# A change to a kernel

A Trainium2 kernel in raw Bass. Each change is traced through the code before it is run; then its result is given, and at the end why.

## The inputs

From the reference program:

~~~python
kernel_name = 'mk_decoder_postln_d2_seqx_r4_3f0a8c'
~~~

The reference program's inputs, by name, type and shape:

~~~text
x: float32 [8, 256, 512]
ctx_1024: float32 [8, 256, 256]
fside_BxSx2_0: float32 [8, 256, 2]
mask_BxS2_bf1: bool [8, 256]
L0_attn_Wq: float32 [2048, 512]
L0_attn_Wkv: float32 [256, 512]
L0_attn_Wkvh: float32 [32, 512]
L0_attn_Wg: float32 [32, 512]
L0_attn_Wout: float32 [512, 2048]
L0_xattn_Wq: float32 [512, 512]
L0_xattn_Wkv: float32 [256, 1024]
L0_xattn_Wout: float32 [512, 512]
L0_xattn_bout: float32 [512]
L0_ffn_gate_w: float32 [8, 512]
L0_ffn_w_up: float32 [1408, 512]
L0_ffn_w_gate: float32 [1408, 512]
L0_ffn_w_down: float32 [512, 1408]
L0_ffn_up_A: float32 [8, 16, 512]
L0_ffn_up_B: float32 [8, 1408, 16]
L0_ffn_gate_A: float32 [8, 16, 512]
L0_ffn_gate_B: float32 [8, 1408, 16]
L0_ffn_down_A: float32 [8, 16, 1408]
L0_ffn_down_B: float32 [8, 512, 16]
L1_attn_Wq: float32 [512, 512]
L1_attn_Wk: float32 [512, 128]
L1_attn_Wv: float32 [512, 128]
L1_attn_Wo: float32 [512, 512]
L1_attn_bo: float32 [512]
L1_xattn_Wq: float32 [512, 2048]
L1_xattn_Wk: float32 [256, 1024]
L1_xattn_Wv: float32 [256, 1024]
L1_xattn_Wo: float32 [2048, 512]
L1_ffn_w1: float32 [2048, 512]
L1_ffn_g1: float32 [512]
L1_ffn_w2: float32 [2048, 512]
L1_ffn_g2: float32 [512]
L1_ffn_w3: float32 [512, 2048]
L1_ffn_g3: float32 [2048]
~~~

## The kernel

This version passes the check below. Parts that the changes do not touch are left out, as marked.

~~~python
from contextlib import ExitStack
import numpy as np
import concourse.bass as bass
from concourse import mybir
F32 = mybir.dt.float32
F16 = mybir.dt.float16
BF16 = mybir.dt.bfloat16
U8 = mybir.dt.uint8
U32 = mybir.dt.uint32
ALU = mybir.AluOpType
ACT = mybir.ActivationFunctionType
X_AXIS = mybir.AxisListType.X
P = 128
B = 8
N = 256
NT = N // P
E = 512
# ... lines 18 to 30 left out
def after(eng, counter, b, n):
    handle, value = counter.count(b, n)
    if value:
        eng.wait_ge(handle, value)
class Steps:
    def __init__(self, eng, counter, b):
        self.eng, self.counter, self.b, self.n = eng, counter, b, 0
    def done(self, ins):
        ins.then_inc(self.counter.handle, 1)
        self.n += 1
        after(self.eng, self.counter, self.b, self.n)
# ... lines 42 to 76 left out
def load_and_split(nc, sc, G, pieces):
    flat = []
    for src, hi, lo in pieces:
# ... lines 80 to 83 left out
        for k0 in range(0, k, step):
            for c0 in range(0, n, width):
                at = (slice(None), slice(k0, min(k, k0 + step)), slice(c0, c0 + width))
                flat.append((src[at], hi[at], lo[at], p, at[1].stop - k0, width))
# ... lines 88 to 91 left out
    with nc.Block() as block:
# ... lines 93 to 101 left out
        def _(act):
            for i, (src, hi, lo, p, k, n) in enumerate(flat):
                act.wait_ge(landed[i % NSTAGE], 16 * (i // NSTAGE + 1))
                act.copy(hi, staged(i, p, k, n)).then_inc(hi_done, 1)
# ... lines 106 to 110 left out
class Feed:
# ... lines 112 to 129 left out
    def has_landed(self, eng, i):
        eng.wait_ge(self.landed[i % self.ring], 16 * (i // self.ring + 1))
    def high(self, act, n):
        for i in range(self.high_at, self.high_at + n):
            kind, src, hi, lo = self.items[i]
            if kind == "split":
                self.has_landed(act, i)
                act.copy(hi, self.staged(i)).then_inc(self.high_done, 1)
            elif kind == "sign":
# ... lines 139 to 144 left out
    def low(self, dve, n):
        for i in range(self.low_at, self.low_at + n):
# ... lines 147 to 152 left out
            elif kind == "split":
                dve.wait_ge(self.high_done, self.highs[i])
                last = dve.tensor_tensor(lo, raw, hi, ALU.subtract)
            elif kind == "sign":
# ... lines 157 to 167 left out
def split_pieces(src, hi, lo, k, n):
    K, M = src.shape[1], src.shape[2]
    out = []
    for c in range(0, M, n):
        for k0 in range(0, K, k):
            at = (slice(None), slice(k0, k0 + k), slice(c, c + n))
# ... lines 174 to 183 left out
def x_high(act, b, s, xT, banks):
    for n in range(NT if b < B else 0):
        after(act, s.x_turned, b, n + 1)
        act.copy(xT[0][:, :, n * P:(n + 1) * P], banks[n][:, :].rearrange("p (k t) -> p k t", k=KE))\
# ... lines 188 to 198 left out
def add_and_norm(dve, s, b, n, y, y_ready, G, steps, scale=None):
    add_and_measure(dve, s, b, n, y, y_ready, G, steps, scale)
    normalize(dve, s, b, n, G)
def add_and_measure(dve, s, b, n, y, y_ready, G, steps, scale=None):
# ... lines 203 to 227 left out
def attn0(nc, G, W):
    H, D = 16, 128
    QC = 4
    HC = H // QC
    NPB = 3
# ... lines 233 to 235 left out
    TURN_Q, TURN_P, PV, WO, NORM = 2, 2, 3, 5, 21
    FIRST, LAST = AT_X[0], (B - 1) * H + NORM + 3
    with Scope(nc, "a0", G.low) as sc:
# ... lines 239 to 267 left out
        prob = sc.sb("prob", [P, NPB, NT, N], F32)
# ... lines 269 to 271 left out
        pT = [sc.sb(f"pT{i}", [P, 2, NT, N], F16) for i in range(2)]
        S, O, Y = G.psS[0], G.psO[0], G.psP
# ... lines 274 to 319 left out
        with nc.Block() as block:
# ... lines 321 to 326 left out
            def _(pool):
# ... lines 328 to 347 left out
                def weigh(a):
                    r = a % NPB
                    pool.wait_ge(s.i_ready, a + 1)
                    pool.tensor_tensor(prob[:, r, 0, 0:P], prob[:, r, 0, 0:P], inv[:, r, 0:1].broadcast_to([P, P]),
                                       ALU.mult)
                    pool.tensor_tensor(prob[:, r, 1, :], prob[:, r, 1, :], inv[:, r, 1:2].broadcast_to([P, N]), ALU.mult)\
# ... lines 354 to 368 left out
            def _(pe):
# ... lines 370 to 388 left out
                def turn_p(a):
                    key = ("p", *divmod(a, H))
                    T, pr = turn_bank(key), prob[:, a % NPB, :, :]
# ... lines 392 to 441 left out
                def scores(a):
# ... lines 443 to 448 left out
                    for n in range(NT):
                        w = (n + 1) * P
                        three(pe, S[:, n * N:n * N + w], qT[0][:, h, n * P:(n + 1) * P], qT[1][:, h, n * P:(n + 1) * P],
                              kT[0][:, h, 0:w], kT[1][:, h, 0:w], True, False)
                        last = pe.matmul(S[:, n * N + w - P:n * N + w], G.ident_b[:, :], G.causal[:, :],
                                         start=False, stop=True, skip_group_check=True)
                    last.then_inc(s.s_ready, 1)
                def pv(a):
# ... lines 457 to 460 left out
                    for m in range(NT):
                        cols = slice(m * P, N)
                        last = three(pe, O[:, cols], v[0][:, b % 2, m, :], v[1][:, b % 2, m, :],
                                     pT[0][:, a % 2, m, cols], pT[1][:, a % 2, m, cols], m == 0, m == NT - 1)
# ... lines 465 to 475 left out
                for t in range(FIRST, LAST):
# ... lines 477 to 497 left out
                    if head(t, PV) is not None:
                        pv(head(t, PV))
            @block.scalar
            def _(act):
                def turned(key, out):
                    act.wait_ge(s.t_ready, turn_no[key] + 1)
                    act.copy(out, turn_bank(key)[:, :].rearrange("p (k t) -> p k t", k=HC)).then_inc(s.t_hi, 1)
                def hi_p(a):
# ... lines 506 to 510 left out
                    for m in range(NT):
                        last = act.mul(pT[0][:, a % 2, m, m * P:N], T[:, m * N + m * P:(m + 1) * N],
                                       kvh_t[:, b % 2, m, H + h:H + h + 1])
                    last.then_inc(s.t_hi, 1)
                def expo(a):
# ... lines 516 to 519 left out
                    act.activation(prob[:, r, 0, 0:P], S[:, 0:P], ACT.Exp, bias=negmax[:, r, 0:1],
                                   accum_out=sums[:, r, 0:1])
                    act.activation(prob[:, r, 1, :], S[:, N:2 * N], ACT.Exp, bias=negmax[:, r, 1:2],
                                   accum_out=sums[:, r, 1:2]).then_inc(s.e_ready, 1)
                def hi_o(a):
                    act.wait_ge(s.o_ready, a + 1)
                    act.copy(oT[0][:, a % H, :], O[:, 0:N]).then_inc(s.o_hi, 1)
# ... lines 527 to 529 left out
                for t in range(FIRST, LAST):
# ... lines 531 to 543 left out
                    for b, n in due(t, AT_X):
                        ps = made(("x", b, n))
                        act.copy(xT[0][:, b % 2, :, n * P:(n + 1) * P], ps[:, :].rearrange("p (k t) -> p k t", k=KE))\
                            .then_inc(s.x_hi, 1)
                    for b, _ in due(t, (AT_KV,)):
                        ps = made(("kv", b, 0))[:, :].rearrange("p (n d) -> p n d", n=NT)
                        act.copy(v[0][:, b % 2, :, :], ps[:, :, D:2 * D]).then_inc(s.v_hi, 1)
# ... lines 551 to 559 left out
                    if head(t, PV) is not None:
                        hi_o(head(t, PV))
            @block.vector
            def _(dve):
# ... lines 564 to 574 left out
                def rowmax(a):
# ... lines 576 to 579 left out
                    dve.tensor_reduce(negmax[:, r, 0:1], S[:, 0:P], X_AXIS, ALU.max, negate=True)
                    dve.tensor_reduce(negmax[:, r, 1:2], S[:, N:2 * N], X_AXIS, ALU.max, negate=True)\
# ... lines 582 to 587 left out
                def lo_p(a):
# ... lines 589 to 591 left out
                    for m in range(NT):
                        last = dve.scalar_tensor_tensor(pT[1][:, r, m, m * P:N], T[:, m * N + m * P:(m + 1) * N],
                                                        kvh_t[:, b % 2, m, H + h:H + h + 1], pT[0][:, r, m, m * P:N],
# ... lines 595 to 640 left out
                for t in range(FIRST, LAST):
# ... lines 642 to 687 left out
                    if head(t, PV) is not None:
                        lo_o(head(t, PV))
# ... lines 690 to 701 left out
        @block.sync
        def _(sp):
            sp.dma_start(pos[:, :, :], W["fside"].rearrange("b (n p) a -> p (b n) a", p=P)).then_inc(landed, 16)
        @block.vector
        def _(dve):
            count = 0
            dve.wait_ge(landed, 16)
            for j in range(4):
                out = ang[:, 0, :, :].rearrange("p t (a j) -> p t a j", a=2)[:, :, :, j]
                last = dve.tensor_scalar(out, pos[:, :, :], float(np.float32(10000.0) ** np.float32(-j / 4)), None,
                                         ALU.mult)
            def then(ins):
                nonlocal count
                count += 1
                ins.then_inc(step, 1)
                dve.wait_ge(step, count)
            then(last)
            then(dve.tensor_scalar(ang[:, 1, :, :], ang[:, 0, :, :], float(np.pi / 2), None, ALU.add))
            then(dve.tensor_scalar(turns[:, :, :, :], ang[:, :, :, :], float(1 / (2 * np.pi)), ROUND, ALU.mult, ALU.add))
            then(dve.tensor_scalar(turns[:, :, :, :], turns[:, :, :, :], ROUND, None, ALU.subtract))
            then(dve.scalar_tensor_tensor(ang[:, :, :, :].rearrange("p a t j -> p (a t j)"),
                                          turns[:, :, :, :].rearrange("p a t j -> p (a t j)"), -TWO_PI_HI,
                                          ang[:, :, :, :].rearrange("p a t j -> p (a t j)"), ALU.mult, ALU.add))
            then(dve.scalar_tensor_tensor(ang[:, :, :, :].rearrange("p a t j -> p (a t j)"),
                                          turns[:, :, :, :].rearrange("p a t j -> p (a t j)"), -TWO_PI_LO,
                                          ang[:, :, :, :].rearrange("p a t j -> p (a t j)"), ALU.mult, ALU.add))
            then(dve.tensor_scalar(ang[:, :, :, :], ang[:, :, :, :], float(np.float32(3.1415925)),
                                   float(np.float32(-3.1415925)), ALU.min, ALU.max))
            dve.wait_ge(sin_done, 1)
            for which, scale in ((0, 0.25), (1, 1.0)):
                t = rope[:, which, :, 0:B * NT, :].rearrange("p a t (j e) -> p a t j e", e=2)
                for e in range(2):
                    dve.tensor_scalar(t[:, 0, :, :, e], trig[:, 1, :, :], scale, None, ALU.mult)
                    dve.tensor_scalar(t[:, 1, :, :, e], trig[:, 0, :, :], scale * (2 * e - 1), None, ALU.mult)
        @block.scalar
        def _(act):
            act.wait_ge(step, 7)
            act.activation(trig[:, :, :, :], ang[:, :, :, :], ACT.Sin).then_inc(sin_done, 1)
def small_attention(nc, G, W, tag, H, D, KVH, causal, from_ctx, wq_dram, wkv_dram, wo_dram, bias_dram, at, w=None, fed=None):
    GD = 4 * D
    HB = P // GD
    QB, KB = H // HB, KVH // HB
    KW = KVH * D
    VW = D + 1
# ... lines 746 to 752 stand in the diff
    SHIFT = 1024.0
    SCALE = float(1.0 / np.sqrt(D))
    KSRC = KC if from_ctx else KE
    KH = H if HB > 1 else KVH
    with Scope(nc, tag, G.low) as sc:
        bias = sc.sb("bias", [P, E], F32)
        if w is not None:
            wq, wkv, wo = w.wq, w.wkv, w.wo
        else:
            wq = [sc.sb(f"wq{i}", [P, KE, E], F16) for i in range(2)]
            wkv = [sc.sb(f"wkv{i}", [P, KSRC, 2 * KW], F16) for i in range(2)]
            wo = [sc.sb(f"wo{i}", [P, KE, E], F16) for i in range(2)]
            pieces = [(kt_view(wq_dram), wq[0][:, :, :], wq[1][:, :, :]),
                      (kt_view(wkv_dram), wkv[0][:, :, :], wkv[1][:, :, :]),
                      (kt_view(wo_dram), wo[0][:, :, :], wo[1][:, :, :])]
        if from_ctx:
            cT = [sc.sb(f"cT{i}", [P, KC, B * N], F16) for i in range(2)]
            pieces.append((kt_view(W["ctxT"]), cT[0][:, :, :], cT[1][:, :, :]))
            rope = sc.sb("rope", [P, 2, 2, B * NT, D], F32)
        if w is None:
            load_and_split(nc, sc, G, pieces)
        if from_ctx:
            xattn0_tables(nc, sc, G, W, rope)
        xT = [sc.sb(f"xT{i}", [P, KE, N], F16) for i in range(2)]
        oT = [sc.sb(f"oT{i}", [P, KE, N], F16) for i in range(2)]
        qS = sc.sb("qS", [P, 2, QB, N], F16)
        kS = sc.sb("kS", [P, 2, KH, N], F16)
        q_stack = sc.sb("q_stack", [P, 2, NT, H, 4, D], F16)
        k_stack = sc.sb("k_stack", [P, NT, KVH, 4, D], F16)
        v_ones = [sc.sb(f"v_ones{i}", [P, NV, NT, KVH, VW], F16) for i in range(2)]
        part = sc.sb("part", [P, 2, 2, E], F32) if from_ctx else None
        prob = sc.sb("prob", [P, NPX, EW], F32)
        pT = [sc.sb(f"pT{i}", [P, NPH, EW], F16) for i in range(2)]
        peak = sc.sb("peak", [P, H, PIECES], F32)
        shift = sc.sb("shift", [P, 1], F32)
        inv = sc.sb("inv", [P, NT, GH], F32)
        o_rows = sc.sb("o_rows", [P, NT, E], F32)
        feed = Feed(sc, "feed", sc.sb("feed", [P, 4, 1024], F32), fed) if fed else None
        SB, ST, OB, PB = G.psS, G.psT, G.psO, G.psP
        s = Names()
        s.bank_ready, s.bank_act, s.bank_dve = sc.sem("bank_ready"), sc.sem("bank_act"), sc.sem("bank_dve")
        s.hi_done, s.v_done = sc.sem("hi_done"), sc.sem("v_done")
        s.s_ready, s.m_done, s.slot_done = sc.sem("s_ready"), sc.sem("m_done"), sc.sem("slot_done")
        s.st_ready, s.e_done, s.pv_done, s.rows_done = (
            sc.sem("st_ready"), sc.sem("e_done"), sc.sem("pv_done"), sc.sem("rows_done"))
        s.rot_parts, s.rot_ready, s.rot_hi = sc.sem("rot_parts"), sc.sem("rot_ready"), sc.sem("rot_hi")
        s.slot_clear, s.stack_ready, s.inv_ready = sc.sem("slot_clear"), sc.sem("stack_ready"), sc.sem("inv_ready")
        s.r_biased, s.chain, s.var_ready, s.rstd_ready, s.x_done = (
            sc.sem("r_biased"), sc.sem("chain"), sc.sem("var_ready"), sc.sem("rstd_ready"), sc.sem("x_done"))
        s.p_hi_act, s.p_lo = sc.sem("p_hi_act"), sc.sem("p_lo")
        s.zeroed, s.landed = sc.sem("zeroed"), sc.sem("bias_landed")
        kv_kinds = (("k", 0), ("k", 1), ("v", 0), ("v", 1)) if from_ctx else (("kv", 0), ("kv", 1))
        sk_uses = [(kind, n, b0, min(8, nb)) for kind, n, nb in
                   (("k", 0, KB), ("k", 1, KB), ("q", 0, QB), ("q", 1, QB)) for b0 in range(0, nb, 8)]
        assert len(sk_uses) == len(at["sk"])
        FIRST, LAST = -H, (B + 1) * H + 5
        def pieces_at(t):
            i, slot = divmod(t, H)
            out = []
            for kind, n in (("x", 0), ("x", 1), *kv_kinds, ("q", 0), ("q", 1)):
                if at[f"{kind}{n}"] == slot and 0 <= i + 1 < B:
                    out.append((kind, i + 1, n))
            for j, place in enumerate(at["sk"]):
                if place == slot and 0 <= i + 1 < B:
                    out.append(("sk", i + 1, j))
            for g in range(NG):
                b, rest = divmod(t - at["peak"] - g * GH, H)
                if rest == 0 and 0 <= b + 1 < B:
                    out.append(("peak", b + 1, g))
            for kind in ("o", "y"):
                for n in range(NT):
                    if at[f"{kind}{n}"] == slot and 0 <= i - 1 < B:
                        out.append((kind, i - 1, n))
            return out
        def feeds(t):
# ... lines 828 to 834 stand in the diff
        for t in range(FIRST, LAST):
            for kind, b, n in pieces_at(t):
                who = frees_bank(kind, n)
                freed_by[who] += 1
                use[kind, b, n] = len(freed)
                freed.append((s.bank_act if who == "act" else s.bank_dve, freed_by[who]))
                if kind in ("x", "o", "v", "kv") or (kind == "q" and not from_ctx):
                    hi_at[kind, b, n] = len(hi_at) + 1
        def bank_of(kind, b, n):
            return PB[use[kind, b, n] % 2]
        def is_free(kind, b, n):
            return freed[use[kind, b, n]]
        def peak_head(t):
            b, h = divmod(t - at["S"], H)
            return (b + 1, h) if 0 <= b + 1 < B else None
        def pv_head(t):
# ... lines 851 to 862 stand in the diff
            return max(use["sk", b, j] for j, u in enumerate(sk_uses) if u[0] == kind)
        with nc.Block() as block:
            @block.sync
            def _(sp):
                sp.dma_start(bias[:, :], bias_dram.rearrange("(a n) -> a n", a=1).broadcast_to([P, E]))\
                    .then_inc(s.landed, 16)
                if feed:
                    feed.fetch(sp, len(feed.items))
                sp.wait_ge(s.landed, 16)
            @block.gpsimd
            def _(pool):
                pool.memset(shift[:, :], -1.0 / SHIFT).then_inc(s.zeroed, 1)
                pool.memset(q_stack[:, :, :, :, 3, :], 0.0).then_inc(s.zeroed, 1)
                pool.memset(k_stack[:, :, :, 3, 1:D], 0.0).then_inc(s.zeroed, 1)
                pool.memset(k_stack[:, :, :, 3, 0:1], SHIFT).then_inc(s.zeroed, 1)
                pool.memset(v_ones[0][:, :, :, :, D:VW], 1.0).then_inc(s.zeroed, 1)
                pool.memset(v_ones[1][:, :, :, :, D:VW], 0.0).then_inc(s.zeroed, 1)
                def add_parts(b, kind, n):
                    u = unit(b, kind, n)
                    pool.wait_ge(s.rot_parts, u + 1)
                    c, sn = part[:, u % 2, 0, :], part[:, u % 2, 1, :]
                    pool.tensor_tensor(c, c, sn, ALU.add).then_inc(s.rot_ready, 1)
                def stack_lo(b, kind, n):
                    u = unit(b, kind, n)
                    pool.wait_ge(s.rot_hi, u + 1)
                    out, hi = (q_stack[:, b % 2, n, :, 1, :], q_stack[:, b % 2, n, :, 0, :]) if kind == "q" else \
                        (k_stack[:, n, :, 2, :], k_stack[:, n, :, 0, :])
                    if kind == "q":
                        pool.memset(q_stack[:, b % 2, n, :, 3, 0:1], 0.0).then_inc(s.slot_clear, 1)
                    pool.tensor_tensor(out, part[:, u % 2, 0, :].rearrange("p (h d) -> p h d", d=D), hi, ALU.subtract)\
                        .then_inc(s.stack_ready, 1)
                def low_p(c):
                    pool.wait_ge(*p_high(c))
                    pool.tensor_tensor(pT[1][:, c % NPH, :], prob[:, c % NPX, :], pT[0][:, c % NPH, :], ALU.subtract)\
                        .then_inc(s.p_lo, 1)
                pool.wait_ge(s.landed, 16)
                for t in range(FIRST, LAST):
                    if 0 <= t - 2 < B * H:
                        low_p(t - 2)
                    if from_ctx:
                        for kind, b, n in pieces_at(t - 2):
                            if kind in ("q", "k"):
                                add_parts(b, kind, n)
                        for kind, b, n in pieces_at(t - 4):
# ... lines 907 to 920 left out
            def _(pe):
# ... lines 922 to 940 left out
                def turn_stack(b, j):
                    kind, n, b0, nb = sk_uses[j]
# ... lines 943 to 950 left out
                    bank = bank_of("sk", b, j)[:, :].bitcast(F16)
# ... lines 952 to 955 left out
                def turn_peaks(b, g):
                    pe.wait_ge(s.slot_done, NG * b + g + 1)
                    bank = bank_of("peak", b, g)[:, :].bitcast(F16)
# ... lines 959 to 979 left out
                def scores(b, h):
                    a = b * H + h
                    if h == 0:
                        for j in range(len(sk_uses)):
                            pe.wait_ge(*is_free("sk", b, j))
                    if a >= 2:
                        pe.wait_ge(s.m_done, a - 1)
                    S, first = SB[a % 2], 0
                    for n in range(NT):
                        w = (n + 1) * P if causal else N
                        last = pe.matmul(S[:, first:first + w], qS[:, b % 2, h // HB, n * P:(n + 1) * P],
                                         kS[:, b % 2, k_of(h), 0:w], start=True, stop=not causal,
                                         skip_group_check=True)
                        if causal:
                            last = pe.matmul(S[:, first + w - P:first + w], G.ident_b[:, :], G.causal[:, :],
# ... lines 995 to 997 left out
                def scores_turned(b, h):
                    c = b * H + h
                    if h % GH == 0:
                        pe.wait_ge(*is_free("peak", b, h // GH))
                    if c >= 2:
                        pe.wait_ge(s.e_done, c - 1)
                    S = ST[c % 2]
                    for m in range(NT):
                        q0 = m * P if causal else 0
                        out = S[:, m * N:m * N + N - q0]
                        last = pe.matmul(out, kS[:, b % 2, k_of(h), m * P:(m + 1) * P], qS[:, b % 2, h // HB, q0:N],
                                         start=True, stop=not causal, skip_group_check=True)
                        if causal:
                            last = pe.matmul(S[:, m * N:m * N + P], G.causal[:, :], G.ident_b[:, :],
                                             start=False, stop=True, skip_group_check=True)
                    last.then_inc(s.st_ready, 1)
                def pv(b, h):
# ... lines 1015 to 1021 left out
                    for n in range(NT):
                        out = OB[j % 2][:, (n * GH + h % GH) * VW:(n * GH + h % GH + 1) * VW]
                        ms = range(n + 1 if causal else NT)
                        for m in ms:
                            q0 = m * N + n * P - (m * P if causal else 0)
                            hk = h * KVH // H
                            last = three(pe, out, pT[0][:, c % NPH, q0:q0 + P], pT[1][:, c % NPH, q0:q0 + P],
                                         v_ones[0][:, b % NV, m, hk, :], v_ones[1][:, b % NV, m, hk, :],
                                         m == 0, m == ms[-1])
                    last.then_inc(s.pv_done, 1)
                pe.wait_ge(s.zeroed, 8 if HB > 1 else 6)
                for t in range(FIRST, LAST):
# ... lines 1034 to 1039 left out
                    for kind, b, n in pieces_at(t):
# ... lines 1041 to 1044 left out
                        elif kind == "sk":
                            turn_stack(b, n)
                        elif kind == "peak":
                            turn_peaks(b, n)
                        elif kind == "o":
                            turn_o(b, n)
                        elif kind == "y":
                            output(b, n)
                        else:
                            project(b, kind, n)
            def move_stack(copy, b, j):
                kind, n, b0, nb = sk_uses[j]
                src = bank_of("sk", b, j)[:, :].bitcast(F16)[:, 0:nb * P].rearrange("p (k t) -> p k t", k=nb)
                rows = slice(n * P, (n + 1) * P)
                if kind == "q":
                    return copy(qS[:, b % 2, b0:b0 + nb, rows], src)
                if HB == 1:
                    return copy(kS[:, b % 2, b0:b0 + nb, rows], src)
                out = kS[:, b % 2, HB * b0:HB * (b0 + nb), rows].rearrange("p (j e) n -> p j e n", e=HB)
                copy(out[0:GD, :, 0, :], src[0:GD])
                return copy(out[GD:P, :, 1, :], src[GD:P])
            @block.scalar
            def _(act):
                def expo(b, h):
                    c = b * H + h
                    act.wait_ge(s.st_ready, c + 1)
                    if c >= NPX:
                        act.wait_ge(s.p_lo, c - NPX + 1)
                    act.activation(prob[:, c % NPX, :], ST[c % 2][:, 0:EW], ACT.Exp).then_inc(s.e_done, 1)
                def q_stack_is_free(b):
                    if b >= 2:
                        act.wait_ge(s.bank_ready, use["peak", b - 2, NG - 1] + 1)
                def k_stack_is_free(b):
                    if b:
                        act.wait_ge(s.bank_ready, last_sk(b - 1, "k") + 1)
                def stack_hi(b, kind, n, src, scale):
                    heads = H if kind == "q" else KVH
                    out = q_stack[:, b % 2, n, :, 0:3:2, :] if kind == "q" else k_stack[:, n, :, 0:2, :]
                    view = src.rearrange("p (h d) -> p h d", d=D)
                    act.mul(out[:, :, 0, :], view, scale)
                    return act.mul(out[:, :, 1, :], view, scale)
                def value(b, n, src):
                    if b >= NV:
                        act.wait_ge(s.pv_done, H * (b - NV + 1))
                    return act.copy(v_ones[0][:, b % NV, n, :, 0:D], src.rearrange("p (h d) -> p h d", d=D))
                act.wait_ge(s.zeroed, 8 if HB > 1 else 6)
# ... lines 1091 to 1097 stand in the diff
                        if kind in ("x", "o"):
                            if kind == "x" and b:
                                act.wait_ge(s.bank_ready, use["q" if from_ctx else "kv", b - 1, NT - 1] + 1)
                                act.wait_ge(s.bank_ready, use["q", b - 1, NT - 1] + 1)
                            if kind == "o" and b:
                                act.wait_ge(s.bank_ready, use["y", b - 1, NT - 1] + 1)
                            hi = xT[0] if kind == "x" else oT[0]
                            act.copy(hi[:, :, rows], bank[:, :].rearrange("p (k t) -> p k t", k=KE))\
                                .then_inc(s.hi_done, 1)
                        elif kind == "v":
                            value(b, n, bank[:, 0:KW]).then_inc(s.hi_done, 1)
                        elif kind == "kv":
                            k_stack_is_free(b)
                            stack_hi(b, "k", n, bank[:, 0:KW], 1.0).then_inc(s.hi_done, 1)
                            value(b, n, bank[:, KW:2 * KW]).then_inc(s.v_done, 1)
                        elif kind == "q" and not from_ctx:
                            q_stack_is_free(b)
                            stack_hi(b, "q", n, bank[:, :], SCALE).then_inc(s.hi_done, 1)
                        elif turned_stack:
                            if b >= 2:
                                act.wait_ge(s.st_ready, H * (b - 1))
                            move_stack(act.copy, b, n).then_inc(s.bank_act, 1)
                        elif kind == "peak":
                            act.copy(qS[:, b % 2, GB * n:GB * (n + 1), :],
                                     bank[:, :].bitcast(F16).rearrange("p (i t) -> p i t", i=GB)[:, :, 0:N])\
# ... lines 1123 to 1130 stand in the diff
                        if from_ctx and kind in ("q", "k"):
                            act.wait_ge(s.rot_ready, unit(b, kind, n) + 1)
                            (q_stack_is_free if kind == "q" else k_stack_is_free)(b)
                            stack_hi(b, kind, n, part[:, unit(b, kind, n) % 2, 0, :], 1.0).then_inc(s.rot_hi, 1)
            @block.vector
            def _(dve):
                chained = [0]
                def step(ins):
                    chained[0] += 1
                    ins.then_inc(s.chain, 1)
                    dve.wait_ge(s.chain, chained[0])
                def rowmax(b, h):
                    a = b * H + h
                    dve.wait_ge(s.s_ready, a + 1)
                    S = SB[a % 2][:, 0:EW].rearrange("p (r m) -> p r m", r=PIECES)
                    dve.tensor_reduce(peak[:, h, :], S, X_AXIS, ALU.max).then_inc(s.m_done, 1)
                def fill_slots(b, g):
                    heads = slice(g * GH, (g + 1) * GH)
                    dve.wait_ge(s.m_done, b * H + (g + 1) * GH)
                    if causal:
                        step(dve.tensor_tensor(peak[:, heads, 1], peak[:, heads, 1], peak[:, heads, 2], ALU.max))
                    dve.tensor_tensor(q_stack[:, b % 2, :, heads, 3, 0], peak[:, heads, 0:NT].rearrange("p h n -> p n h"),
                                      shift[:, 0:1].rearrange("p (n h) -> p n h", n=1).broadcast_to([P, NT, GH]),
                                      ALU.mult).then_inc(s.slot_done, 1)
                def rotate_parts(b, kind, n):
                    u = unit(b, kind, n)
                    ps = bank_of(kind, b, n)
                    dve.wait_ge(s.bank_ready, use[kind, b, n] + 1)
                    if u >= 2:
                        dve.wait_ge(s.stack_ready, u - 1)
                    tab = rope[:, 0 if kind == "q" else 1, :, b * NT + n:b * NT + n + 1, :]
                    dve.tensor_tensor(part[:, u % 2, 0, :].rearrange("p (h d) -> p h d", d=D),
                                      ps[:, :].rearrange("p (h d) -> p h d", d=D),
                                      tab[:, 0, :, :].broadcast_to([P, H, D]), ALU.mult)
                    pairs = ps[:, :].rearrange("p (h j e) -> p h j e", j=D // 2, e=2)
                    out = part[:, u % 2, 1, :].rearrange("p (h j e) -> p h j e", j=D // 2, e=2)
                    sin = tab[:, 1, :, :].rearrange("p a (j e) -> p a j e", e=2)
                    dve.tensor_tensor(out[:, :, :, 0], pairs[:, :, :, 1],
                                      sin[:, :, :, 0].broadcast_to([P, H, D // 2]), ALU.mult)
                    dve.tensor_tensor(out[:, :, :, 1], pairs[:, :, :, 0],
                                      sin[:, :, :, 1].broadcast_to([P, H, D // 2]), ALU.mult).then_inc(s.bank_dve, 1)
                    dve.wait_ge(*is_free(kind, b, n))
                    dve.memset(G.junk[:, :], 0.0).then_inc(s.rot_parts, 1)
                def low_value(b, n, src):
# ... lines 1175 to 1177 left out
                def low(b, kind, n):
# ... lines 1179 to 1185 left out
                    elif kind == "q":
                        st = q_stack[:, b % 2, n, :, :, :]
                        dve.memset(st[:, :, 3, 0:1], 0.0)
                        ins = dve.scalar_tensor_tensor(st[:, :, 1, :], bank[:, :].rearrange("p (h d) -> p h d", d=D),
                                                       SCALE, st[:, :, 0, :], ALU.mult, ALU.subtract)
                    elif kind == "v":
                        ins = low_value(b, n, bank[:, 0:KW])
                    else:
                        dve.wait_ge(s.v_done, NT * b + n + 1)
                        low_value(b, n, bank[:, KW:2 * KW])
                        ins = dve.tensor_tensor(k_stack[:, n, :, 2, :], bank[:, 0:KW].rearrange("p (h d) -> p h d", d=D),
                                                k_stack[:, n, :, 0, :], ALU.subtract)
                    ins.then_inc(s.bank_dve, 1)
                def rows_of(b, g):
                    j = NG * b + g
                    dve.wait_ge(s.pv_done, b * H + (g + 1) * GH)
                    O = OB[j % 2][:, 0:NT * GH * VW].rearrange("p (n h d) -> p n h d", n=NT, h=GH)
                    if j:
                        dve.wait_ge(s.rows_done, j)
                    dve.reciprocal(inv[:, :, :], O[:, :, :, D]).then_inc(s.inv_ready, 1)
                    dve.wait_ge(s.inv_ready, j + 1)
                    if g == 0 and b:
                        dve.wait_ge(s.bank_ready, use["o", b - 1, NT - 1] + 1)
                    dve.tensor_tensor(o_rows[:, :, g * GH * D:(g + 1) * GH * D].rearrange("p n (h d) -> p n h d", d=D),
                                      O[:, :, :, 0:D], inv[:, :, :].rearrange("p n (h a) -> p n h a", a=1)
                                      .broadcast_to([P, NT, GH, D]), ALU.mult).then_inc(s.rows_done, 1)
                def measure(b, n):
                    dve.wait_ge(s.bank_ready, use["y", b, n] + 1)
                    dve.wait_ge(s.r_biased, NT * b + n + 1)
                    dve.tensor_tensor(G.r[:, n, :], bank_of("y", b, n)[:, :], G.r[:, n, :], ALU.add)\
                        .then_inc(s.bank_dve, 1)
                    dve.wait_ge(*is_free("y", b, n))
                    step(dve.bn_stats(G.stats[:, n, :], G.r[:, n, :]))
                    dve.memset(G.junk[:, :], 0.0)
                    step(dve.bn_aggr(G.mv[:, n, :], G.stats[:, n, :]))
                    dve.tensor_scalar(G.ve[:, n:n + 1], G.mv[:, n, 1:2], EPS, None, ALU.add).then_inc(s.var_ready, 1)
                def normalize(b, n):
                    dve.wait_ge(s.rstd_ready, NT * b + n + 1)
                    dve.tensor_scalar(G.x[:, b * NT + n, :], G.r[:, n, :], G.mv[:, n, 0:1], G.rstd[:, n:n + 1],
                                      ALU.subtract, ALU.mult).then_inc(s.x_done, 1)
                if HB > 1:
                    halves = kS[:, :, :, :].rearrange("p c (j e) n -> p c j e n", e=HB)
                    dve.memset(halves[GD:P, :, :, 0, :], 0.0).then_inc(s.zeroed, 1)
                    dve.memset(halves[0:GD, :, :, 1, :], 0.0).then_inc(s.zeroed, 1)
                dve.wait_ge(s.zeroed, 8 if HB > 1 else 6)
                for t in range(FIRST, LAST):
                    for kind, b, n in pieces_at(t - 1):
                        if kind in ("x", "o", "v", "kv") or (kind == "q" and not from_ctx):
# ... lines 1234 to 1240 stand in the diff
                            move_stack(dve.tensor_copy, b, n).then_inc(s.bank_dve, 1)
                        elif kind == "y":
                            measure(b, n)
                    if (found := peak_head(t)) is not None:
                        b, h = found
                        rowmax(b, h)
                        if h % GH == GH - 1:
                            fill_slots(b, h // GH)
                    if (found := pv_head(t - 1)) is not None and found[1] % GH == GH - 1:
                        rows_of(found[0], found[1] // GH)
                    for kind, b, n in pieces_at(t - 4):
                        if kind == "y":
                            normalize(b, n)
                    if feeds(t):
                        feed.low(dve, 1)
def xattn0(nc, G, W):
    small_attention(nc, G, W, "c0", 32, 16, 32, False, True, W["L0_xattn_Wq"], W["L0_xattn_Wkv"], W["L0_xattn_Wout"],
                    W["L0_xattn_bout"],
                    {"k0": 0, "k1": 1, "x0": 2, "x1": 4, "q0": 5, "q1": 7, "o0": 8, "o1": 9, "y0": 17, "y1": 20,
                     "v0": 24, "v1": 26, "sk": [6, 8, 10, 11, 12, 13, 14, 15], "S": 18, "peak": 27, "PV": 5})
def attn1(nc, G, W):
    w = G.c1
    fed = [piece for d, pair, n in ((W["L1_xattn_Wk"], w.wk, E), (W["L1_xattn_Wv"], w.wv, E), (W["ctxT"], w.cT, E),
                                    (W["L1_xattn_Wq"], w.wq, E))
           for piece in split_pieces(kt_view(d), pair[0], pair[1], 2, n)]
    small_attention(nc, G, W, "a1", 16, 32, 4, True, False, W["L1_attn_Wq"], W["L1_attn_Wkv"], W["L1_attn_Wo"],
                    W["L1_attn_bo"],
                    {"x0": 0, "x1": 0, "kv0": 1, "kv1": 2, "q0": 3, "q1": 4, "o0": 5, "o1": 6, "y0": 11, "y1": 12,
                     "sk": [4, 5, 7, 7, 8, 8], "S": 10, "peak": 14, "PV": 5}, G.a1, fed)
def ffn0(nc, G, W):
    HID = 1408
    TH_ = HID // P
    NE, R = 8, 16
    NU = 4
    with Scope(nc, "f0", G.low) as sc:
        def pair(name, shape):
            return [sc.sb(f"{name}{i}", shape, F16) for i in range(2)]
        wug = pair("wug", [P, KE, 2 * HID])
        wA = pair("wA", [P, KE, 2 * P])
        wB = pair("wB", [P, 1, 2 * HID])
        wd = pair("wd", [P, TH_, E])
        dA = pair("dA", [P, TH_, P])
        dB = pair("dB", [P, 1, E])
        wr = pair("wr", [P, KE, NE])
        load_and_split(nc, sc, G, [(kt_view(d), w[0][:, :, :], w[1][:, :, :]) for d, w in (
            (W["f0_up_gateT"], wug), (W["f0_A"], wA), (W["f0_B"], wB), (W["f0_downT"], wd), (W["f0_dA"], dA), (W["f0_dB"], dB),
            (W["f0_router"], wr))])
        xT = pair("xT", [P, KE, N])
        expert_of = sc.sb("expert_of", [P, P], F32)
        row_pick = sc.sb("row_pick", [2, 2, P], F16)
        logits = sc.sb("logits", [P, NT, NE], F32)
        top = sc.sb("top", [P, NT, 8], F32)
        top_at = sc.sb("top_at", [P, NT, 8], U32)
        top_f = sc.sb("top_f", [P, NT, 8], F32)
        picked = sc.sb("picked", [P, 2, NT, P], F16)
        mask = sc.sb("mask", [P, 2, N], F16)
        dmask = sc.sb("dmask", [P, N], F16)
        wneg = sc.sb("wneg", [2, 1], F32)
        wexp = sc.sb("wexp", [2, N], F32)
        wsum = sc.sb("wsum", [2, 1], F32)
        winv = sc.sb("winv", [2, 1], F32)
        wts = pair("wts", [2, N])
        c = sc.sb("c", [P, 2, N], F32)
        act_a = sc.sb("act_a", [P, 2, N], F32)
        am = sc.sb("am", [P, 2, 2, N], F32)
        a_part = pair("a_part", [P, 2, 2, N])
        sil = sc.sb("sil", [P, 2, 2, N], F32)
        h = sc.sb("h", [P, 2, 2, N], F32)
        ch = sc.sb("ch", [P, 2, 3, N], F32)
        chs = pair("chs", [P, 2, 3, N])
        zm = sc.sb("zm", [P, 2, N], F32)
        zs = pair("zs", [P, N])
        w = G.a1
        feed = Feed(sc, "feed", sc.sb("feed", [P, 3, 1024], F32),
                    split_pieces(kt_view(W["L1_attn_Wq"]), w.wq[0], w.wq[1], 2, E)
                    + split_pieces(kt_view(W["L1_attn_Wkv"]), w.wkv[0], w.wkv[1], 4, 2 * P)
                    + split_pieces(kt_view(W["L1_attn_Wo"]), w.wo[0], w.wo[1], 2, E))
        U = [G.psS[0], G.psS[1], G.psP[1], G.psP[0]]
        Z, Y = G.psO[1], G.psT
# ... lines 1320 to 1354 left out
        with nc.Block() as block:
# ... lines 1356 to 1480 left out
            def _(act):
                x_high(act, 0, s, xT, G.psS)
                for b in range(B):
                    after(act, s.a_ready, b, 1)
                    act.copy(act_a[:, :, :], G.psP[1][:, :].rearrange("p (u n) -> p u n", u=2))\
# ... lines 1486 to 1489 left out
                    for i in range(TH_ + 2):
# ... lines 1491 to 1501 left out
                        if i == 1:
                            after(act, s.c_wide, b, 1)
                            act.copy(c[:, :, :], G.psO[1][:, :].rearrange("p (j n) -> p j n", j=2))\
                                .then_inc(s.c_ready.handle, 1)
                        if i >= 2:
# ... lines 1507 to 1509 left out
                            act.copy(chs[0][:, t % 2, :, :], ch[:, t % 2, :, :]).then_inc(s.ch_hi.handle, 1)
# ... lines 1511 to 1584 left out
def xattn1(nc, G, W):
    H, KVH, D = 16, 8, 128
    NS, NPB = 2, 3
    SCALE = float(1.0 / np.sqrt(np.float32(D)))
    with Scope(nc, "c1", G.low, G.c1_at) as sc:
# ... lines 1590 to 1601 left out
        pT = pair("pT", [P, 2, NT, N])
# ... lines 1603 to 1613 left out
        prob = up.sb("prob", [P, NPB, NT, N], F32)
        larger = sc.sb("larger", [P, 2, 1024], F16)
        drams = [kt_view(W[f"L1_ffn_w{i}T"]) for i in (1, 2, 3)]
        fed = split_pieces(kt_view(W["L1_xattn_Wo"]), wo[0], wo[1], 2, E)
        for i, d in enumerate(drams):
            for j in range(8):
                k, c = divmod(j, 2) if i < 2 else (j, 0)
                src = d[:, k:k + 1, c * 1024:(c + 1) * 1024] if i < 2 else d[:, 2 * j:2 * j + 2, :]
                fed.append(("sum", src, None, part[:, i, 4 * j:4 * j + 4]))
        for c in range(4):
            for i in range(2):
                for k in (0, 2):
                    at = (slice(None), slice(k, k + 2), slice(c * E, (c + 1) * E))
                    fed.append((("sign", "signs")[len(fed) % 2], drams[i][at], G.w12[i][at], i))
        feed = Feed(sc, "feed", up.sb("feed", [P, 3, 1024], F32), fed, G.thr, larger)
# ... lines 1629 to 1654 left out
        SB, Y = G.psS, G.psP
        PR = [G.psO[0], G.psO[1], G.psP[0], G.psP[1]]
        with nc.Block() as block:
# ... lines 1658 to 1671 left out
            def _(pool):
# ... lines 1673 to 1677 left out
                for b in range(B):
                    if b + 1 < B:
                        see(b + 1)
                    for h in range(H):
                        after(pool, s.i_ready, b, h + 1)
                        pool.tensor_tensor(
                            prob[:, h % NPB, :, :], prob[:, h % NPB, :, :],
# ... lines 1685 to 1689 left out
            def _(pe):
# ... lines 1691 to 1697 left out
                for b in range(B):
# ... lines 1699 to 1703 left out
                    for i in range(NPR):
# ... lines 1705 to 1715 left out
                        elif i < NK + NV:
# ... lines 1717 to 1732 left out
                    def scores(h):
                        if h >= NS:
                            after(pe, s.e_ready, b, h - NS + 1)
                        S, hk = SB[h % NS], h // 2
                        for n in range(NT):
                            out = S[:, n * N:(n + 1) * N]
# ... lines 1739 to 1741 left out
                        pe.matmul(S[:, :].rearrange("p (n m) -> p n m", n=NT), ones_b[:, :], hidden, start=False,
                                  stop=True, skip_group_check=True).then_inc(s.s_ready.handle, 1)
                    def turn_p(h):
                        T = G.psT[h % 2]
                        after(pe, s.p_ready, b, h + 1)
                        turn(b, h, [(T[:, m * N + n * P:m * N + (n + 1) * P], prob[:, h % NPB, n, m * P:(m + 1) * P])
                                    for m in range(NT) for n in range(NT)])
                    def pv(h):
# ... lines 1750 to 1753 left out
                        for m in range(NT):
                            last = three(pe, G.psO[r][:, 0:N], v[0][:, m, cols], v[1][:, m, cols],
                                         pT[0][:, r, m, :], pT[1][:, r, m, :], m == 0, m == NT - 1)
# ... lines 1757 to 1781 left out
            def _(act):
                act.wait_ge(masks_ready, 4)
                x_high(act, 0, s, xT, G.psS)
                for b in range(B):
                    after(act, s.seen_ready, b, 1)
                    for i in range(NPR):
# ... lines 1788 to 1790 left out
                        if i < NK:
                            last = act.copy(kT[0][:, 2 * i:2 * i + 2, :], two)
                        elif i < NK + NV:
# ... lines 1794 to 1807 left out
                    def expo(h):
# ... lines 1809 to 1811 left out
                        S, r = SB[h % NS], h % NPB
                        for n in range(NT):
                            last = act.activation(prob[:, r, n, :], S[:, n * N:(n + 1) * N], ACT.Exp,
                                                  bias=negmax[:, r, n:n + 1], accum_out=sums[:, r, n:n + 1])
                        last.then_inc(s.e_ready.handle, 1)
                    def hi_p(h):
# ... lines 1818 to 1820 left out
                        act.copy(pT[0][:, h % 2, :, :], G.psT[h % 2][:, :].rearrange("p (m n) -> p m n", m=NT))\
                            .then_inc(s.t_hi.handle, 1)
                    def hi_o(h):
                        after(act, s.o_ready, b, h + 1)
                        act.copy(oT[0][:, h, :], G.psO[h % 2][:, 0:N]).then_inc(s.o_hi.handle, 1)
# ... lines 1826 to 1836 left out
            def _(dve):
# ... lines 1838 to 1851 left out
                for b in range(B):
                    steps = Steps(dve, s.chain, b)
                    after(dve, s.seen_ready, b, 1)
                    for i in range(NPR):
# ... lines 1856 to 1861 left out
                        elif i < NK + NV:
# ... lines 1863 to 1890 left out
                    def lo_p(h):
                        after(dve, s.t_hi, b, h + 1)
                        dve.tensor_tensor(pT[1][:, h % 2, :, :], G.psT[h % 2][:, :].rearrange("p (m n) -> p m n", m=NT),
                                          pT[0][:, h % 2, :, :], ALU.subtract).then_inc(s.t_lo.handle, 1)
# ... lines 1895 to 1927 left out
def ffn1(nc, G, W):
# ... lines 1929 to 1933 left out
    with Scope(nc, "f1", G.low, G.c1_at) as sc:
# ... lines 1935 to 1937 left out
        fed = [(("sign", "signs")[j % 2], w3_dram[:, 2 * j:2 * j + 2, :], w3[:, 2 * j:2 * j + 2, :], 2) for j in range(8)]
        feed = Feed(sc, "feed", up.sb("feed", [P, 4, 1024], F32), fed, G.thr, up.sb("larger", [P, 2, 1024], F16))
# ... lines 1940 to 1961 left out
        XT, HT, Y = G.psT[0], [G.psT[1], G.psO[0]], G.psO[1]
# ... lines 1963 to 1973 left out
        with nc.Block() as block:
            @block.sync
            def _(sp):
                feed.fetch(sp, len(fed))
# ... lines 1978 to 2025 left out
            def _(pe):
# ... lines 2027 to 2059 left out
                def down(t):
                    if 0 <= t < T:
                        if t:
                            pe.wait_ge(s.x_done, t)
                        else:
                            pe.wait_ge(feed.done, len(fed))
# ... lines 2066 to 2278 left out
def plan(nc, G):
    G.low = -(-nc.sbuf_base // 32) * 32
    sizes = (("wq", [P, KE, E]), ("wkv", [P, KE, 2 * P]), ("wo", [P, KE, E]))
    G.a1_at = TOP - sum(2 * span(shape, F16) for _, shape in sizes)
    a1 = Scope(nc, "a1", G.a1_at)
    G.a1 = Names()
    G.a1.wq, G.a1.wkv, G.a1.wo = ([a1.sb(f"{name}{i}", shape, F16) for i in range(2)] for name, shape in sizes)
    sizes = (("wq", [P, KE, 2048]), ("wk", [P, KC, 1024]), ("wv", [P, KC, 1024]), ("cT", [P, KC, B * N]))
    G.c1_at = G.a1_at - sum(2 * span(shape, F16) for _, shape in sizes)
    c1 = Scope(nc, "c1", G.c1_at, G.a1_at)
    G.c1 = Names()
    G.c1.wq, G.c1.wk, G.c1.wv, G.c1.cT = ([c1.sb(f"{name}{i}", shape, F16) for i in range(2)] for name, shape in sizes)
    f1 = Scope(nc, "f1", G.c1_at, G.a1_at)
    G.w12 = [f1.sb(f"wq{i}", [P, KE, 2048], F16) for i in range(2)]
    G.w3 = f1.sb("wq2", [P, 16, E], F16)
    G.g12 = f1.sb("g12", [P, 2, E], F32)
    G.g3 = f1.sb("g3", [P, 4 * E], F32)
def build(nc, W, out, layers=6):
    with ExitStack() as stack:
        G = Names()
        G.STAGE, G.NSTAGE = 1024, 14
        def sb(name, shape, dt):
            return stack.enter_context(nc.sbuf_tensor(name, shape, dt))
        G.x = sb("x_all", [P, B * NT, E], F32)
        G.ident = sb("ident", [P, P], F32)
        G.ident_b = sb("ident_b", [P, P], BF16)
        G.ident_h = sb("ident_h", [P, P], F16)
        G.causal = sb("causal", [P, P], BF16)
        G.ones = sb("ones", [P, N], F32)
        G.ones_h = sb("ones_h", [P, P], F16)
        G.minus_half = sb("minus_half", [P, 1], F32)
        G.junk = sb("junk", [P, 1], F32)
        G.r = sb("ln_r", [P, NT, E], F32)
        G.stats = sb("ln_stats", [P, NT, 6], F32)
        G.mv = sb("ln_mv", [P, NT, 2], F32)
        G.ve = sb("ln_ve", [P, NT], F32)
        G.rstd = sb("ln_rstd", [P, NT], F32)
        G.c127 = sb("c127", [P, 3], F32)
        G.thr = sb("thr", [P, 6], F32)
        G.out = out.rearrange("b (n p) e -> p (b n) e", p=P)
        plan(nc, G)
        bank = lambda name: stack.enter_context(nc.psum_tensor(name, [P, 512], F32))
        G.psS = [bank("psS0"), bank("psS1")]
        G.psT = [bank("psT0"), bank("psT1")]
        G.psO = [bank("psO0"), bank("psO1")]
        G.psP = [bank("psP0"), bank("psP1")]
# ... lines 2325 to 2349 left out
def kernel(**inputs):
# ... lines 2351 to 2369 left out
    for name, value in host.items():
        value = np.ascontiguousarray(value)
        arrays[f"in_{name}"] = value
        W[name] = nc.dram_tensor(f"in_{name}", value.shape, mybir.dt.from_np(value.dtype),
# ... lines 2374 to 2378 left out
~~~

## The check

Each version is built for the chip and then run in the instruction-level simulator with its race detector on. The run must end, and the outputs must be finite and agree with the reference within bounds. A version can fail by a data race, a semaphore race, a deadlock, NaN or inf, wrong values, a read of memory that it has not written, or a refusal by the build. The simulator fills memory that was never written with NaN and refuses most reads of bytes that still belong to an earlier tile.

## Change 1, to the kernel above

~~~diff
--- before.py
+++ after.py
@@ -746,7 +746,7 @@
     NG = 4
     GH = H // NG
     GB = GH // HB
-    NPX, NPH = 3, 6
+    NPX, NPH = 4, 6
     NV = 2 if from_ctx else 3
     PIECES = 3 if causal else 2
     EW = 3 * P if causal else 2 * N
@@ -828,7 +828,7 @@
             return feed is not None and t >= 0 and t % 6 == 3 and t // 6 < len(feed.items)
         def frees_bank(kind, n):
             if kind == "sk":
-                return "act" if n % 2 else "dve"
+                return "act" if sk_uses[n][0] == "q" else "dve"
             return "act" if kind == "peak" else "dve"
         use, freed, hi_at, v_at = {}, [], {}, {}
         freed_by = {"act": 0, "dve": 0}
@@ -851,12 +851,12 @@
             b, h = divmod(t - at["PV"], H)
             return (b, h) if 0 <= b < B else None
         def p_high(c):
-            return s.p_hi_act, c + 1
+            return s.p_hi_act, c // 2 + 1
         def round_p(eng, copy, c):
-            eng.wait_ge(s.e_done, c + 1)
+            eng.wait_ge(s.e_done, c + 2)
             if c >= NPH:
-                eng.wait_ge(s.pv_done, c - NPH + 1)
-            copy(pT[0][:, c % NPH, :], prob[:, c % NPX, :]).then_inc(p_high(c)[0], 1)
+                eng.wait_ge(s.pv_done, c - NPH + 2)
+            copy(pT[0][:, c % NPH:c % NPH + 2, :], prob[:, c % NPX:c % NPX + 2, :]).then_inc(p_high(c)[0], 1)
         def unit(b, kind, n):
             return 4 * b + (0 if kind == "k" else 2) + n
         def last_sk(b, kind):
@@ -1091,7 +1091,7 @@
                 for t in range(FIRST, LAST):
                     for kind, b, n in pieces_at(t - 1):
                         rows = slice(n * P, (n + 1) * P)
-                        turned_stack = kind == "sk" and n % 2
+                        turned_stack = kind == "sk" and frees_bank(kind, n) == "act"
                         if kind in ("x", "o", "v", "kv", "peak") or turned_stack or (kind == "q" and not from_ctx):
                             bank = bank_of(kind, b, n)
                             act.wait_ge(s.bank_ready, use[kind, b, n] + 1)
@@ -1123,8 +1123,8 @@
                                 .then_inc(s.bank_act, 1)
                     if 0 <= t < B * H:
                         expo(*divmod(t, H))
-                    if 0 <= t - 1 < B * H:
-                        round_p(act, act.copy, t - 1)
+                    if 0 <= t - 2 < B * H and t % 2 == 0:
+                        round_p(act, act.copy, t - 2)
                     if feeds(t):
                         feed.high(act, 1)
                     for kind, b, n in pieces_at(t - 3):
@@ -1234,7 +1234,7 @@
                             low(b, kind, n)
                         elif kind in ("q", "k"):
                             rotate_parts(b, kind, n)
-                        elif kind == "sk" and n % 2 == 0:
+                        elif kind == "sk" and frees_bank(kind, n) == "dve":
                             dve.wait_ge(s.bank_ready, use[kind, b, n] + 1)
                             if b >= 2:
                                 dve.wait_ge(s.st_ready, H * (b - 1))
~~~

### Trace

1. The diff, hunk by hunk.
- `NPX, NPH = 4, 6`: `prob` becomes `[P, 4, EW]` F32 and `expo` reuses a slot after four heads. It affects c0 and a1.
- `frees_bank`: "sk" banks go by kind, q to ACT and k to DVE. It affects `bank_act`, `bank_dve`, `freed`, `qS` and `kS`.
- `p_high`: the value is `c // 2 + 1`. `round_p`: it copies two slots, waits `e_done >= c+2` and `pv_done >= c-NPH+2`.
- ACT `turned_stack` and the DVE "sk" branch follow `frees_bank`.
- ACT loop: `round_p(t-2)` on even t.

2. Does the pair slice leave its buffer or wrap? c is even. `c % 6` is 0, 2 or 4 and `c % 4` is 0 or 2, so the slices end at 6 and 4 at most. First trip is t=2, c=0. A middle trip is c=8: pT slots 2:4, prob slots 0:2. The last is t=B*H, c=B*H-2, which covers head B*H-1. B*H is 128 or 256, even, and `LAST` is beyond it. Every head is rounded once.

3. Is the producer complete? `e_done >= c+2` means heads 0 to c+1 are written. `expo(c+1)` was issued at t=c+1, so ACT does not wait on something it issues later.

4. Can `expo` overwrite a `prob` slot in use? At head c=4 it waits `p_lo >= 1`, so `low_p(0)` has finished. `low_p(0)` waited `p_hi_act >= 1`, the pair copy of 0 and 1. For c=5 it waits `p_lo >= 2`, `low_p(1)`. Slots 0 and 1 are released properly.

5. Can pT be overwritten before PE reads it? Pair c=6 waits `pv_done >= 2`, so pv of heads 0 and 1 is done. `low_p(7)` writes pT[1] slot 1 after `p_hi_act >= 4`, which carries that same wait. PE's own waits in `pv` are in lines left out; `low_p`'s `p_lo` implies the high copy in any case.

6. A cycle? Pool at t waits ACT's `round_p(t-2)` at t. Before it, ACT runs `expo(t)`, which needs `low_p(t-4)`, Pool's trip t-2. `round_p(t-2)` needs pv(t-7), which PE issues at t-2, and that needs low parts Pool issued at t-4. ACT's `rot_ready` wait stands after `round_p` and needs Pool's trip t-1. For c0, k0 has `stack_lo` in Pool trip 4 and its turn at 6. These chains lead back to earlier trips, so no cycle appears in the printed lines.

7. The ownership change. `freed_by` counts in the order of `pieces_at`; ACT and DVE run through the same order one trip later, and both branches now ask `frees_bank`. In a1, uses are k0, k1, q0, q0, q1, q1, so DVE takes 2 and ACT 4; in c0 each takes 4. `scores` waits `is_free` for every j. Reuse of `qS` and `kS` is held by `st_ready >= H*(b-1)` on both engines. ACT's moves at slots 7 and 8 in a1 precede `expo` in the trip. Both engines could already make both kinds of copy. Nothing is lost.

8. Space, because `prob` grows by 1536 bytes per partition in a1 and 2048 in c0. Globals, rounded to 32: x_all 32768, ident 512, ident_b, ident_h, causal 768, ones 1024, ones_h 256, two [P,1] 64, ln_r 4096, small ones 224. The sum is 39712, so `G.low` is at least about 39712.

9. a1 scope: bias 2048, xT 4096, oT 4096, qS 2*16*256*2 = 16384, kS 4096, q_stack 16384, k_stack 2048, v_ones 2*1600, prob 4*384*4 = 6144, pT 9216, peak 192, shift and inv 64, o_rows 4096, feed 16384. The sum is 88448. It ends at 39712 + 88448 = 128160; with NPX=3 it ended at 126624.

10. What lies above? `G.a1_at = TOP - 20480` (8192 + 4096 + 8192). `G.c1_at` is lower by 32768 + KC*(4096+4096+8192). KC is in left-out lines. Bounds: f1 puts w12 32768, w3 16384, g12 4096 and g3 8192 = 61440 between `c1_at` and `a1_at`, so 32768 + 16384*KC must reach 61440 and KC >= 2. c0 needs 39712 + 144224 + 12288*KC with NPX=3; KC=3 gives 220800, beyond 208 KiB. So KC is 2 and `c1_at = TOP - 86016`.

11. TOP is not printed. The Trainium skill's SBUF page gives 224 KiB less 16 KiB of descriptor scratch, about 208 KiB = 212992. That gives `c1_at` = 126976. The old a1 end 126624 leaves 352 bytes; the new end 128160 runs 1184 bytes past it. For c0 the new end is 39712 + 146272 + 24576 = 210560, inside 212992.

12. Which bytes collide? `feed` is a1's last tensor, 111776 to 128160, and its slot 3 is 124064 to 128160. Its last 1184 bytes are the first 1184 of `c1.wq[0]`, allocated first at `c1_at`. `attn1` feeds exactly these: wk 2 items, wv 2, cT 4, then wq items 8 to 15. Item 8 has ACT write wq[0][:, 0:2, 0:512], bytes 0 to 1023 of that tensor. Item 11 uses slot 3.

13. Does anything order those? `has_landed(act, 8)` waits `landed[0]`, the semaphore of slot 0 only. The DMA of item 11 lands on `landed[3]`, and ring reuse concerns item 7. So item 8's ACT write and item 11's DMA write to the same bytes are unordered. Item 15's DMA later overwrites finished wq columns too, which would also spoil values in xattn1.

14. Would the build stop it first? `Scope(nc, tag, G.low)` names no ceiling at `c1_at`, while c1 and f1 pass one explicitly. The check inside `Scope` is left out; with a default of TOP, 128160 passes. A refusal remains possible.

15. Weighing: the pair protocol and bank ownership close. The fault forecast is the enlarged a1 scratch reaching into the prefetched c1 weights, met as an unordered overlap in attn1. It depends on `TOP`, which is an estimate here.

Verdict before the run: it fails with a data race (chance of passing: 27 in 100).

### Result

The version failed with a data race.

~~~text
RaceCondition: Single-core race (core 0)
WRITE(c1_wq0_55) without proper synchronization with prior op WRITE(a1_feed_30229) that updates a1_feed_landed3 to 48, but this WRITE only waited on a1_feed_landed3 >= 32. The prior op is SDMA packets on HWDGE queue of SP (qSPDynamicHW) engines 0,1,2,3,4,5,6,7,8,9,10,11,12,13,14,15 (#83 on engine 0).
Prior Instruction I-30253 :  SP DMACopy wait:S[a1_feed_done]>=8 out=[dt.float32@a1_feed_30229_set+3072:[[4096, 128], [512, 2], [1, 512]]] in=[dt.float32@in_L1_xattn_Wq_set+524800:[[2048, 128], [262144, 2], [1, 512]]] queue=qSPDynamicHW mode=Copy oob_is_err=True cce_op=AluOpType.bypass single_packet=False ant_dge_precooked=True  update:S[a1_feed_landed3]+=16
Current Instruction I-35287 : ACT TensorCopy wait:S[a1_feed_landed0]>=48 out=[dt.float16@c1_wq0_55_set:[[8192, 128], [2048, 2], [1, 512]]] in=[dt.float32@a1_feed_30229_set:[[4096, 128], [1, 1024]]]  update:S[a1_feed_high]++1
~~~

## Trying a fix

Steps 12 and 13 found it: item 11's fetch into `feed` slot 3 raises `landed3` to 48, and item 8's ACT copy into `c1_wq0` waits on `landed0`. a1 must shrink 1184 bytes; dropping one 4096-byte feed slot keeps the pairs whole.

~~~diff
--- before.py
+++ after.py
@@ -788,5 +788,5 @@
         inv = sc.sb("inv", [P, NT, GH], F32)
         o_rows = sc.sb("o_rows", [P, NT, E], F32)
-        feed = Feed(sc, "feed", sc.sb("feed", [P, 4, 1024], F32), fed) if fed else None
+        feed = Feed(sc, "feed", sc.sb("feed", [P, 3, 1024], F32), fed) if fed else None
         SB, ST, OB, PB = G.psS, G.psT, G.psO, G.psP
         s = Names()
~~~

a1 now ends at 124064, below both the old end 126624 and the estimated `c1_at` 126976. `ffn0` and `xattn1` already give `Feed` three slots, so its ring likely follows the buffer's shape. Items are consumed six trips apart, and each refill waits for its slot's previous item, so no new cycle appears. The remaining risk is a fault in the pair protocol or bank ownership that the race hid, since the run stopped in attn1. Chance of passing: 87 in 100.

The patched version passed the check.

The pass confirms that one ring slot less in attn1 removes the overlap and that pairs and bank ownership hold together in the simulator; the patched version was not run on a chip. "a1 must shrink 1184 bytes" rests on an assumed `TOP`, and the ring following the buffer's shape was a guess. The patch cures the fault and gives up one slot of fetch-ahead. `Scope(nc, tag, G.low)` still names no ceiling at `G.c1_at`.

## Why change 1 failed

The deciding rule comes from the code: `has_landed` makes an item wait for its own slot's semaphore, which orders nothing against a later DMA into another slot. Before the change only the separate byte ranges protected these writes.

A chip would be harmed: item 15's DMA refills slot 3 after item 8's weights are written, so its float32 bytes land on finished `wq` data (not run).

The trace in hindsight. Steps 8 to 13 decided it; the sums 39712, 88448, 144224 and 128160 recount correctly, and 126976 follows from the assumed `TOP`.

Step 6 is false at "low parts Pool issued at t-4": `low_p(t-7)` runs in Pool trip t-5; the edge still points backwards. Step 12 is incomplete at "bytes 0 to 1023 of that tensor": the copy also writes bytes 4096 to 5119, as `[2048, 2]` shows.

The `TOP` of step 11 was taken from the skill's 208 KiB, and KC in step 10 was deduced by bounds. The first run settles that the ranges overlap and that the build, open in step 14, does not refuse them. The patched version, with a1 ending at 124064, passes and bears out step 15 on the pairs and the banks. Neither run fixes `TOP` exactly.

To carry over. When a buffer grows in a scope that others share the memory with, add up the scope in bytes against the start of any hand-placed region above it that is live in the same phase. Where they overlap, semaphores help only if no write lands on bytes whose contents are still needed; otherwise the ranges must be kept apart.
